# A change to a kernel

A Trainium2 kernel in Tile for eight cores. Each change is traced through the code before it is run; then its result is given, and at the end why.

## The inputs

From the reference program:

~~~python
kernel_name = 'mk_recurrent_d1_jaxref_r8_b58ba0'
_drawn_inputs = setup_float32
def setup_float32(seed: int=0):
    np.random.seed(seed)
    _w = jnp.asarray
    def _L0_attn_setup():
        import jax, jax.numpy as jnp
        import numpy as np
        EMBED_DIM = 256
        NUM_HEADS = 32
        HEAD_DIM = EMBED_DIM // NUM_HEADS
        BATCH = 2
        SEQ_LEN = 256
        key = jax.random.key(0)
        ks = jax.random.split(key, 5)
        scale = 1.0 / np.sqrt(EMBED_DIM)
        x = jax.random.normal(ks[0], (BATCH, SEQ_LEN, EMBED_DIM), dtype=jnp.float32)
        Wq = jax.random.normal(ks[1], (EMBED_DIM, EMBED_DIM), dtype=jnp.float32) * scale
        Wk = jax.random.normal(ks[2], (EMBED_DIM, EMBED_DIM), dtype=jnp.float32) * scale
        Wv = jax.random.normal(ks[3], (EMBED_DIM, EMBED_DIM), dtype=jnp.float32) * scale
        Wo = jax.random.normal(ks[4], (EMBED_DIM, EMBED_DIM), dtype=jnp.float32) * scale
        return {'x': x, 'Wq': Wq, 'Wk': Wk, 'Wv': Wv, 'Wo': Wo}
    _L0_attn_in = _L0_attn_setup()
    def _L0_ffn_setup():
        import jax, jax.numpy as jnp
        import numpy as np
        N_GROUP = 8
        TOPK_GROUP = 3
        TOP_K = 6
        ROUTED_SCALE = 1.0
        key = jax.random.key(0)
        ks = jax.random.split(key, 8)
        B, S, H, I, E = (2, 256, 256, 128, 32)
        SI = 2 * I
        s = 0.02
        return {'hidden_states': jax.random.normal(ks[0], (B, S, H), jnp.float32), 'gate_weight': jax.random.normal(ks[1], (E, H), jnp.float32) * s, 'w1': jax.random.normal(ks[2], (E, I, H), jnp.float32) * s, 'w2': jax.random.normal(ks[3], (E, H, I), jnp.float32) * s, 'w3': jax.random.normal(ks[4], (E, I, H), jnp.float32) * s, 'sw1': jax.random.normal(ks[5], (SI, H), jnp.float32) * s, 'sw2': jax.random.normal(ks[6], (H, SI), jnp.float32) * s, 'sw3': jax.random.normal(ks[7], (SI, H), jnp.float32) * s}
    _L0_ffn_in = _L0_ffn_setup()
    _d = {'L0_attn_x': _L0_attn_in['x'], 'L0_attn_Wq': _L0_attn_in['Wq'], 'L0_attn_Wk': _L0_attn_in['Wk'], 'L0_attn_Wv': _L0_attn_in['Wv'], 'L0_attn_Wo': _L0_attn_in['Wo'], 'L0_ffn_gate_weight': _L0_ffn_in['gate_weight'], 'L0_ffn_w1': _L0_ffn_in['w1'], 'L0_ffn_w2': _L0_ffn_in['w2'], 'L0_ffn_w3': _L0_ffn_in['w3'], 'L0_ffn_sw1': _L0_ffn_in['sw1'], 'L0_ffn_sw2': _L0_ffn_in['sw2'], 'L0_ffn_sw3': _L0_ffn_in['sw3']}
    _x0 = _d['L0_attn_x']
    _d['L0_attn_x'] = jax.random.normal(jax.random.fold_in(jax.random.key(0), 1), (8, 512, 256), dtype=_x0.dtype)
    del _x0
    return _d
def setup_float32(seed=0):
    import zlib
    import numpy as np
    out = dict(_drawn_inputs(seed))
    spreads = {}
    factors = {'L0_attn_Wq': 7.196,
     'L0_attn_Wk': 7.267,
     'L0_attn_Wv': 7.167,
     'L0_attn_Wo': 7.189,
     'L0_ffn_gate_weight': 8.0,
     'L0_ffn_w1': 8.0,
     'L0_ffn_w2': 8.0,
     'L0_ffn_w3': 8.0,
     'L0_ffn_sw1': 7.606,
     'L0_ffn_sw2': 7.551,
     'L0_ffn_sw3': 7.53}
    for name, (base, spread) in spreads.items():
        noise = np.random.default_rng([zlib.crc32(name.encode()), seed]).standard_normal(out[name].shape)
        drawn = base * np.exp(spread * noise) if base else spread * noise
        out[name] = jnp.asarray(drawn.astype(out[name].dtype))
    for name, factor in factors.items():
        out[name] = (out[name] * factor).astype(out[name].dtype)
    return out
def setup_inputs():
    return {k: jnp.asarray(v).astype(jnp.bfloat16) for k, v in setup_float32(0).items()}
~~~

## The kernel

This version passes the check below. Parts that the changes do not touch are left out, as marked.

~~~python
import numpy as np
import concourse.bass as bass
import concourse.tile as tile
from concourse import mybir
from concourse.libnrt import PhysicalAddress
from concourse.masks import make_identity, make_upper_triangular
from concourse.replica_groups import get_dma_mask_from_physical, logical_to_physical_core_id
BF = mybir.dt.bfloat16
F32 = mybir.dt.float32
F32R = mybir.dt.float32r
ALU = mybir.AluOpType
ACT = mybir.ActivationFunctionType
X = mybir.AxisListType.X
GROUPS = [list(range(8))]
ALL = ("core_a", "core_b", "hbm")
def input_shard_spec():
    return {
        "L0_attn_x": (ALL, None, None),
        "L0_ffn_sw1": (ALL, None),
        "L0_ffn_sw2": (ALL, None),
        "L0_ffn_sw3": (ALL, None),
        "L0_attn_Wv": (ALL, None),
    }
ENG = mybir.EngineType
NTANH = 3
NDIRECT = 3
CAP = 128
def kernel(tc: tile.TileContext, ins: dict, outs: list) -> None:
    nc = tc.nc
    with tc.manual_schedule(engines={ENG.PE, ENG.Activation, ENG.DVE, ENG.Pool, ENG.SP}):
        _body(tc, nc, ins, outs[0])
def _body(tc, nc, ins, out):
    from contextlib import ExitStack
    x_d = ins["L0_attn_x"]
    act = nc.scalar.activation
    ISC = float(1.0 / np.sqrt(8.0))
    V, P_, T = nc.vector, nc.gpsimd, nc.tensor
    with ExitStack() as st:
        sb = st.enter_context(tc.sbuf_pool(name="sb", bufs=1))
        wk = st.enter_context(tc.sbuf_pool(name="wk", bufs=3))
        dr = st.enter_context(tc.tile_pool(name="dr", bufs=1, space=bass.MemoryType.DRAM))
        ps_m = st.enter_context(tc.psum_pool(name="ps_m", bufs=1))
        ps_h = st.enter_context(tc.psum_pool(name="ps_h", bufs=2))
        ps_y = st.enter_context(tc.psum_pool(name="ps_y", bufs=1))
        def S(name, shape, dt=BF):
            return sb.tile(shape, dt, name=name)
        gw = S("gw", [32, 256])
        xb = S("xb", [128, 4, 256])
        w1n = S("w1n", [128, 4, 256])
        w3n = S("w3n", [128, 4, 256])
        w2n = S("w2n", [128, 4, 2, 128])
        wq, wkk, wo = [S(n, [128, 2, 256]) for n in ("wq", "wkk", "wo")]
        sw1, sw3, sw2, wv = [S(n, [32, 256]) for n in ("sw1", "sw3", "sw2", "wv")]
        ones = S("ones", [128, 128])
        ident = S("ident", [128, 128])
        identr = S("identr", [128, 128], F32R)
        zer = S("zer", [128, 256])
        scr = S("scr", [128, 1], F32)
        epst = S("epst", [128, 1], F32)
# ... lines 60 to 65 left out
        shT = S("shT", [128, 8, 256])
        s_sb = S("s_sb", [128, 4, 256])
        pieces = [(0, 2), (2, 2)]
        osb = [S(f"osb{i}", [128, n, 256]) for i, (j0, n) in enumerate(pieces)]
        oall = [S(f"oall{i}", [128, 8 - i, n, 256]) for i, (j0, n) in enumerate(pieces)]
        pid = nc.sync.partition_id()
        ld = nc.sync.dma_start
        for j in (0, 2):
            nc.scalar.dma_start(out=xb[:, j : j + 2], in_=x_d[0, :, :].rearrange("(p j) e -> p j e", j=4)[:, j : j + 2])
        nc.scalar.dma_start(out=gw[:], in_=ins["L0_ffn_gate_weight"][:, :])
        w1v = ins["L0_ffn_w1"].rearrange("(c r) i h -> i r c h", r=8)[:, bass.ds(pid, 1)].rearrange("i r c h -> i (r c) h")
        w3v = ins["L0_ffn_w3"].rearrange("(c r) i h -> i r c h", r=8)[:, bass.ds(pid, 1)].rearrange("i r c h -> i (r c) h")
        w2v = ins["L0_ffn_w2"].rearrange("(c r) (k p) i -> p r c k i", r=8, p=128)[:, bass.ds(pid, 1)].rearrange("p r c k i -> p (r c) k i")
        def ldw(ld, a, b):
            ld(out=w1n[:, a:b], in_=w1v[:, a:b])
            ld(out=w3n[:, a:b], in_=w3v[:, a:b])
            for e in range(a, b):
                ld(out=w2n[:, e], in_=w2v[:, e])
        def ldk(t, key):
            ld(out=t[:], in_=ins[key].rearrange("(k p) f -> p k f", p=128))
        ldw(ld, 0, 1)
        ldw(ld, 1, 2)
        ldw(ld, 2, 3)
        for t, key in ((sw1, "L0_ffn_sw1"), (sw3, "L0_ffn_sw3"), (sw2, "L0_ffn_sw2"), (wv, "L0_attn_Wv")):
            ld(out=t[:], in_=ins[key][:, :])
        ldk(wkk, "L0_attn_Wk")
        ldk(wq, "L0_attn_Wq")
        cc = st.enter_context(tc.collective(
            replica_groups=GROUPS, shared_outs=[w[:] for w in [wt, sall] + oall], sems=16))
        V.memset(zer[:], 0.0)
        V.memset(scr[:], 1.0)
        V.memset(ones[:], 1.0)
# ... lines 98 to 102 left out
        iota = S("iota", [128, 256, 2])
        iota1 = S("iota1", [128, 256])
        P_.iota(iota1[:], pattern=[[1, 256]], base=0, channel_multiplier=0, allow_small_or_imprecise_dtypes=True)
        P_.tensor_copy(out=iota[:], in_=iota1[:].unsqueeze(2).to_broadcast([128, 256, 2]))
        P_.tensor_copy(out=identr[:], in_=ident[:])
        slot = S("slot", [128, 1], F32)
        P_.iota(slot[:], pattern=[[0, 1]], base=0, channel_multiplier=1, allow_small_or_imprecise_dtypes=True)
        def warm(n, wps):
            for _ in range(n):
                T.matmul(wps[:], zer[:, 0:128], zer[:], start=True, stop=True)
        rr = [0]
        def hp(shape, dt, name):
            rr[0] += 1
            k = rr[0] % 3
            if k == 0:
                return mp(shape, dt, name)
            return ps_h.tile(shape, dt, name=name, tag=("h1", "h3")[k - 1])
        def cp(eng, o, i):
            if eng is nc.scalar:
                eng.copy(out=o, in_=i)
            else:
                eng.tensor_copy(out=o, in_=i)
        def transposes(blocks, dst, eng, name, alloc=None, shape=None):
            n = len(blocks)
            w = blocks[0].shape[0]
            p = (alloc or hp)([128, n, w], BF, name)
            for q, b in enumerate(blocks):
                T.transpose(p[:, q, :], b, ident[:w, :w])
            cp(eng, dst, p[:].rearrange("p (k j) t -> p k j t", j=shape[2]) if shape else p[:])
        mk = [0, 2]
        def mp(shape, dt, name):
            mk[0] += 1
            if mk[1] == 0:
                return ps_m.tile(shape, dt, name=name, tag="m1")
            if mk[1] == 3:
                return ps_m.tile(shape, dt, name=name, tag="m0") if mk[0] % 2 else ya(shape, dt, name)
            return ps_m.tile(shape, dt, name=name, tag=f"m{mk[0] % mk[1]}")
        def ya(shape, dt, name):
            return ps_y.tile(shape, dt, name=name, tag="ya")
        def yb(shape, dt, name):
            return ps_y.tile(shape, dt, name=name, tag="yb")
        pk = [1]
        def pp(shape, dt, name):
            pk[0] += 1
            return (yb if pk[0] % 2 else mp)(shape, dt, name)
        gT = S("gT", [128, 2, 32])
        xrT = S("xrT", [128, 2, 512])
        def e_xrT(jp):
            transposes([xb[:, j, k * 128 : (k + 1) * 128] for k in range(2) for j in (jp, jp + 1)],
                       xrT[:, :, jp * 128 : jp * 128 + 256].rearrange("p k (j t) -> p k j t", j=2), nc.scalar, f"xrp{jp}",
                       shape=[128, 2, 2, 128])
# ... lines 154 to 165 left out
        def wblocks(c):
            b = [w1n[:, c, k * 128 : (k + 1) * 128] for k in range(2)]
            b += [w3n[:, c, k * 128 : (k + 1) * 128] for k in range(2)]
            return b + [w2n[:, c, k, :] for k in range(2)]
        def weights(c, eng, alloc=None, q0=0):
            transposes(wblocks(c)[q0:], wsend[:, c, q0 * 128 :].rearrange("p (q i) -> p q i", i=128), eng, f"wp{c}", alloc)
        winc = [None] * 6
        def wsendout(c):
            d, src = {0: (wa0, wsend[:, 0, 0:512]), 4: (wb0, wsend[:, 0, 512:768]),
                      5: (sall[:].rearrange("p r q i -> p r (q i)"), ssend[:].rearrange("p q i -> p (q i)"))}.get(
                          c) or (wall[c], wsend[:, c, :])
            winc[c] = cc.remote_dma_broadcast_einops(d, src, remote_sem=cc.sems[c], repeat="R p f -> S p R f")
        def wwait(c):
            dst = {0: wa0, 4: wb0, 5: sall[:]}[c] if c in (0, 4, 5) else wall[c]
            cc.wait_inc(cc.sems[c], winc[c], acquire=[dst])
            if c == 5:
                for a, b in ((0, 4), (6, 8)):
                    P_.tensor_copy(out=shT[:, a:b].rearrange("p q (r i) -> p q r i", r=8),
                                   in_=sall[:, :, a:b].rearrange("p r q i -> p q r i"))
        xc = S("xc", [128, 3, 256], F32)
        P_.tensor_tensor(out=xc[:], in0=xb[:, 1:4, :], in1=mv[:, 1:4, 0:1].to_broadcast([128, 3, 256]),
                         op=ALU.subtract)
# ... lines 188 to 195 left out
        V.tensor_tensor(out=mg[:], in0=gs_ps[:].to_broadcast([128, 4, 32]),
                        in1=mv[:, :, 0:1].to_broadcast([128, 4, 32]), op=ALU.mult)
# ... lines 198 to 212 left out
        w2_ps = ps_m.tile([128, 8, 128], BF, name="w2_ps", tag="m0")
        for q, b in enumerate(wblocks(1)[4:]):
            T.transpose(w2_ps[:, 6 + q, :], b, ident[:])
        def w2_blocks(a, b):
            for q in range(a, b):
                T.transpose(w2_ps[:, q, :], wblocks(2)[q], ident[:])
        w2_blocks(0, 2)
        xnb = S("xnb", [128, 4, 256])
        def e_xnb(j):
            V.tensor_scalar(out=xnb[:, j, :], in0=xb[:, j, :], scalar1=mv[:, j, 0:1], scalar2=rstd[:, j : j + 1],
                            op0=ALU.subtract, op1=ALU.mult)
        nmr = S("nmr", [128, 1], F32)
        L = S("L", [128, 4, 32], F32)
        V.tensor_tensor(out=L[:], in0=lg_ps[:], in1=mg[:], op=ALU.subtract)
        V.reciprocal(out=rstd[:], in_=std[:])
        xnr = S("xnr", [128, 4, 256], F32R)
        xnT = S("xnT", [128, 2, 512])
        P_.tensor_tensor(out=xnr[:, 1:4, :], in0=xc[:], in1=rstd[:, 1:4].unsqueeze(2).to_broadcast([128, 3, 256]),
                         op=ALU.mult)
# ... lines 232 to 234 left out
        V.tensor_reduce(out=gm[:].rearrange("p j g -> p (j g)"),
                        in_=L[:].rearrange("p j (g q) -> p (j g) q", q=4), axis=X, op=ALU.max)
        V.scalar_tensor_tensor(out=nmr[:], in0=mv[:, 1, 0:1], scalar=-1.0, in1=rstd[:, 1:2], op0=ALU.mult, op1=ALU.mult)
# ... lines 238 to 243 left out
        V.tensor_tensor(out=msk[:], in0=gm[:], in1=g8[:, :, 2:3].to_broadcast([128, 4, 8]), op=ALU.is_ge)
        nb = S("nb", [128, 4], F32)
        V.scalar_tensor_tensor(out=nb[:], in0=g8[:, :, 0], scalar=-1.0, in1=rstd[:], op0=ALU.mult, op1=ALU.mult)
        zz = S("zz", [128, 4], F32)
        rank_ps = ps_m.tile([128, 4, 8], F32, name="rank_ps", tag="m1")
# ... lines 249 to 255 left out
        def e_ex(j):
            act(out=ex[:, j, :], in_=L[:, j, :], func=ACT.Exp, bias=nb[:, j : j + 1], scale=rstd[:, j : j + 1],
                accum_out=zz[:, j : j + 1])
# ... lines 259 to 262 left out
        V.tensor_tensor(out=ind[:], in0=gm[:], in1=g8[:, :, 2:3].to_broadcast([128, 4, 8]), op=ALU.is_lt)
        e_xnb(0)
        posb = S("posb", [128, 2, 8, 2])
# ... lines 266 to 270 left out
        pos_d = dr.tile([2, 16, 128], BF, name="pos_d")
        posT = S("posT", [32, 128])
        def e_pos():
            ps = ps_m.tile([32, 128], BF, name="pos_ps", tag="m1")
            T.transpose(ps[:], posb[:].rearrange("p h g j -> p (h g j)"), ident[:])
            V.tensor_copy(out=posT[:], in_=ps[:])
            ld(out=pos_d[:].rearrange("h r t -> (h r) t"), in_=posT[:])
        def pos_all(half, g0=0, g1=8, ld=ld):
            ld(out=Sg[:, half, g0:g1].rearrange("p g j t -> p (g j) t"),
               in_=pos_d[half, 2 * g0 : 2 * g1].partition_broadcast(128))
        def e_Sg(half, g0, g1):
            v = Sg[:, half, g0:g1].rearrange("p g j t -> p (g j t)")
            V.tensor_scalar(out=v, in0=v, scalar1=slot[:, 0:1], scalar2=None, op0=ALU.is_equal)
        def onehots(half, g0, g1):
            V.tensor_tensor(out=Gt[:, half, g0:g1],
                            in0=iota[:, 0:128, :].unsqueeze(1).to_broadcast([128, g1 - g0, 128, 2]),
                            in1=posb[:, half, g0:g1, :].unsqueeze(2).to_broadcast([128, g1 - g0, 128, 2]),
                            op=ALU.is_equal)
# ... lines 289 to 295 left out
        V.tensor_scalar(out=xnr[:, 0, :], in0=xb[:, 0, :], scalar1=mv[:, 0, 0:1], scalar2=rstd[:, 0:1],
                        op0=ALU.subtract, op1=ALU.mult)
# ... lines 298 to 304 left out
        def xr(g):
            return w3n[:, g - 2, :] if g < 6 else w1n[:, g - 6, :]
        x_r = dr.tile([256, 256], BF, name="x_r")
# ... lines 308 to 310 left out
        ce_d = dr.tile([2, 32, 128], BF, name="ce_d")
        cebc = S("cebc", [128, 64, 128])
        def gather(ps, half, onehot_of):
            for k in range(2):
                for jj in range(2):
                    T.matmul(ps[:, k, :], xnb[:, half * 2 + jj, k * 128 : (k + 1) * 128], onehot_of(jj),
                             start=(jj == 0), stop=(jj == 1))
        def prep_x(half, gs, eng=None, alloc=None):
            n = len(gs)
            ps = (alloc or pp)([128, n, 2, 128], F32, "xg_ps")
            for i, g in enumerate(gs):
                gather(ps[:, i], half, lambda jj: Gt[:, half, g, :, jj])
            cp(eng or nc.scalar, xg[:, half * 8 + gs[0] : half * 8 + gs[0] + n], ps[:])
# ... lines 324 to 330 left out
        def e_sel(j):
            V.scalar_tensor_tensor(out=sel[:, j, :], in0=ml[:, j, :], scalar=m8[:, j, 5:6], in1=ex[:, j, :],
                                   op0=ALU.is_ge, op1=ALU.mult, accum_out=ss[:, j : j + 1])
        def e_den(js):
            V.scalar_tensor_tensor(out=den[:, js], in0=zz[:, js], scalar=1e-20, in1=ss[:, js], op0=ALU.mult, op1=ALU.add)
        def e_recip(js):
            V.reciprocal(out=den[:, js], in_=den[:, js])
        def e_comb(js):
            for j in range(js.start, js.stop):
                V.tensor_scalar(out=comb[:, j, :, 0:4], in0=sel[:, j, :].rearrange("p (g q) -> p g q", q=4),
                                scalar1=den[:, j : j + 1], scalar2=None, op0=ALU.mult)
        first, second = slice(0, 2), slice(2, 4)
        e_sel(0)
        e_sel(1)
        e_den(first)
        onehots(1, 0, 2)
        e_recip(first)
        e_comb(first)
        e_sel(2)
        e_sel(3)
        e_den(second)
        P_.tensor_copy(out=xnb[:, 2:4, :], in_=xnr[:, 2:4, :])
        G = S("G", [128, 2, 256], F32R)
        def e_ce(half, eng, alloc=mp):
            tiles = [(half, g) for g in range(8)] + ([(1, 0)] if half == 0 else [])
            n = len(tiles)
            ps = alloc([128, n, 5], F32, "csl_ps")
            for i, (hf, g) in enumerate(tiles):
                for jj in range(2):
                    T.matmul(ps[:, i, :], Gt[:, hf, g, :, jj], comb[:, hf * 2 + jj, g, :],
                             start=(jj == 0), stop=(jj == 1))
            cp(eng, csl[:].rearrange("p h c -> p (h c)")[:, half * 32 : half * 32 + 4 * n].rearrange("p (g q) -> p g q", q=4),
               ps[:, :, 0:4])
            if half:
                cp(eng, ixb[:], ps[:, :, 4])
            if half == 0:
                diag(dg[2], csl[:, 1, 0:4])
        def e_tok():
            for j in range(4):
                P_.iota(comb[:, j, :, 4], pattern=[[0, 8]], base=128 * (j % 2), channel_multiplier=1,
                        allow_small_or_imprecise_dtypes=True)
        def rows_out():
            ld(out=x_r[:].rearrange("(j p) e -> p j e", p=128), in_=xnb[:, 2:4])
        def rows_in(gs):
            P_.tensor_copy(out=ixu[:, gs[0] : gs[-1] + 1], in_=ixb[:, gs[0] : gs[-1] + 1])
            for g in gs:
                P_.indirect_dma_start(out=xr(g), out_offset=None, in_=x_r[:],
                                      in_offset=bass.IndirectOffsetOnAxis(ap=ixu[:, g : g + 1], axis=0))
        def prep_r(gs, alloc=None):
            n = len(gs)
            ps = (alloc or pp)([128, n, 2, 128], BF, "xr_ps")
            for i, g in enumerate(gs):
                for k in range(2):
                    T.transpose(ps[:, i, k, :], xr(g)[:, k * 128 : (k + 1) * 128], ident[:])
            cp(nc.scalar, xg[:, 8 + gs[0] : 8 + gs[0] + n], ps[:])
        def diag(dst, c):
            P_.tensor_tensor(out=dst[:], in0=ident[:].unsqueeze(1).to_broadcast([128, 4, 128]),
                             in1=c.unsqueeze(2).to_broadcast([128, 4, 128]), op=ALU.mult)
        def e_c(g):
            ps = ya([128, 4], F32, "c_ps")
            for jj in range(2):
                T.matmul(ps[:], Gt[:, 0, g, :, jj], comb[:, jj, g, 0:4], start=(jj == 0), stop=(jj == 1))
            cp(V, csl1[:], ps[:])
            diag(dg[1], csl1[:])
        def e_ceT(half, eng, alloc=mp):
            ps = alloc([32, 128], BF, "cT_ps")
            T.transpose(ps[:], csl[:, half], ident[:])
            cp(eng, cT[:, half], ps[:])
            ld(out=ce_d[half], in_=cT[:, half])
            for lo, hi in ((4, 16), (16, 32)) if half else ((8, 12), (12, 16)):
                ld(out=cebc[:, half * 32 + lo : half * 32 + hi, :], in_=ce_d[half, lo:hi, :].partition_broadcast(128))
                if half:
                    pos_all(1, lo // 16 * 4, lo // 16 * 4 + 4)
        def e_ce2():
            nc.scalar.dma_start(out=cebc[:, 16:32, :], in_=ce_d[0, 16:32, :].partition_broadcast(128))
            pos_all(0, 4, 8, nc.scalar.dma_start)
            ldk(wo, "L0_attn_Wo")
            rows_out()
        def e_gate():
            P_.tensor_copy(out=gate[:], in_=zrow[:, 0:1])
            wsendout(2)
        def e_w2():
            cp(V, wsend[:, 2, :].rearrange("p (q i) -> p q i", q=6), w2_ps[:, 0:6])
            mk[0], mk[1] = 1, 2
        def e_w1():
            cp(nc.scalar, wsend[:, 1, 512:768].rearrange("p (q i) -> p q i", q=2), w2_ps[:, 6:8])
            wsendout(1)
            e_tok()
            P_.tensor_copy(out=wk32[:], in_=wkk[:])
            P_.tensor_copy(out=wq32[:], in_=wq[:])
        def e_xnT():
            ps = mp([128, 2, 4, 128], BF, "xnT_ps")
            for k in range(2):
                for j in range(4):
                    T.transpose(ps[:, k, j, :], xnb[:, j, k * 128 : (k + 1) * 128], ident[:])
            cp(V, xnT[:].rearrange("p k (j t) -> p k j t", j=4), ps[:])
        G_ps = yb([128, 2, 256], F32, "G_ps")
        for eb in range(2):
            for n, j in enumerate((1, 2, 3, 0)):
                T.matmul(G_ps[:, eb, :], xnr[:, j, eb * 128 : (eb + 1) * 128], xnr[:, j, :],
                         start=(n == 0), stop=(n == 3))
        M = S("M", [128, 2, 256], F32R)
        ldw(ld, 3, 4)
        A = S("A", [128, 2, 256])
        smax = S("smax", [128, 2], F32)
        gate = S("gate", [128, 1], F32)
        zrow = S("zrow", [128, 2], F32)
        att = {}
        def e_ssend():
            ps = ya([128, 8, 32], BF, "ssp")
            for q in range(8):
                src = (sw1, sw3, sw2, wv)[q // 2]
                T.transpose(ps[:, q, :], src[:, (q % 2) * 128 : (q % 2 + 1) * 128], ident[:32, :32])
            cp(nc.scalar, ssend[:], ps[:])
            wsendout(5)
            pos_all(0, 0, 4, nc.scalar.dma_start)
        def e_M():
            M_ps = yb([128, 2, 256], F32, "M_ps")
            for eb in range(2):
                for k in range(2):
                    T.matmul(M_ps[:, eb, :], G[:, k, eb * 128 : (eb + 1) * 128], wk32[:, k, :],
                             start=(k == 0), stop=(k == 1))
            e_ceT(0, nc.scalar)
            cp(nc.scalar, M[:], M_ps[:])
        def e_S():
            S_ps = yb([128, 2, 256], F32, "S_ps")
            for eb in range(2):
                for k in range(2):
                    T.matmul(S_ps[:, eb, :], wq32[:, k, eb * 128 : (eb + 1) * 128], M[:, k, :],
                             start=(k == 0), stop=(k == 1))
            V.tensor_reduce(out=smax[:], in_=S_ps[:], axis=X, op=ALU.max)
            V.tensor_scalar(out=smax[:], in0=smax[:], scalar1=-ISC, scalar2=None, op0=ALU.mult)
            att["S"] = S_ps
        def e_exp():
            S_ps = att["S"]
            for eb in range(2):
                act(out=A[:, eb, :], in_=S_ps[:, eb, :], func=ACT.Exp, bias=smax[:, eb : eb + 1], scale=ISC,
                    accum_out=zrow[:, eb : eb + 1])
        SH = -1
        def units(g):
            if g == SH:
                return [([shT[:, k, q * 128 : (q + 1) * 128] for k in range(2)],
                         [shT[:, 2 + k, q * 128 : (q + 1) * 128] for k in range(2)],
                         sall[:, :, 4 + q, :]) for q in range(2)]
            r = []
            for q in range(4):
                w = wt[:, g // 2, g % 2 * 4 + q, :]
                r.append(([w[:, k * 128 : (k + 1) * 128] for k in range(2)],
                          [w[:, 256 + k * 128 : 256 + (k + 1) * 128] for k in range(2)], w[:, 512:768]))
            return r
        def weigh(ps, g, half, onehot_of):
            for q in range(4):
                for jj in range(2):
                    j = half * 2 + jj
                    T.matmul(ps[:, q, :], comb[:, j, g, q : q + 1].to_broadcast([128, 128]),
                             onehot_of(jj), start=(jj == 0), stop=(jj == 1))
        def hidden(g, rhs, nk, cbc_of, tanh=False, mid=(), keep=False, pre=(), btw=()):
            us = units(g)
            nu = len(us)
            h1 = ps_h.tile([128, nu, nk], F32, name="h1", tag="h1")
            h3 = ps_h.tile([128, nu, nk], F32, name="h3", tag="h3")
            for q, (a, b, _) in enumerate(us):
                for k in range(2):
                    T.matmul(h1[:, q, :], a[k], rhs[k], start=(k == 0), stop=(k == 1))
            for q, (a, b, _) in enumerate(us):
                if q == 2:
                    for f in btw:
                        f()
                for k in range(2):
                    T.matmul(h3[:, q, :], b[k], rhs[k], start=(k == 0), stop=(k == 1))
            gt = wk.tile([128, nu, nk], BF, name="g", tag="g")
            h = hsb if keep else wk.tile([128, nu, nk], BF, name="h", tag="h")
            if tanh:
                th = wk.tile([128, nu, nk], F32, name="th", tag="th")
                act(out=th[:], in_=h1[:], func=ACT.Tanh, scale=0.5)
                V.scalar_tensor_tensor(out=gt[:], in0=th[:], scalar=1.0, in1=h1[:], op0=ALU.add, op1=ALU.mult)
            else:
                act(out=gt[:], in_=h1[:], func=ACT.Silu)
            for f in pre:
                f()
            cbc = cbc_of()
            for f in mid:
                f()
            if cbc is None:
                V.tensor_tensor(out=h[:], in0=h3[:], in1=gt[:], op=ALU.mult)
                return h, lambda: None
            u = wk.tile([128, nu, nk], BF, name="u", tag="u")
            V.tensor_tensor(out=u[:], in0=h3[:], in1=cbc, op=ALU.mult)
            return h, lambda: V.tensor_tensor(out=h[:], in0=u[:], in1=gt[:], op=ALU.mult)
        ys, yt = [None, None], [None]
        steps = ([(0, 0), (1, 0), (0, 1), (2, 0), (3, 0), (SH, 0), (SH, 1)] + [(g, 0) for g in range(4, 8)]
                 + [(g, 1) for g in range(1, 8)])
        hsb = S("hsb", [128, 2, 256])
        def front(i):
            g, half = steps[i]
            if g == SH:
                return hidden(g, [xnT[:, k, half * 256 : half * 256 + 256] for k in range(2)], 256, lambda: None, keep=half == 1)
            def cbc_of():
                if i < NDIRECT:
                    ps = mp([128, 4, 128], F32, "cb_ps")
                    if i:
                        for q in range(4):
                            T.matmul(ps[:, q, :], ones[:], dg[i][:, q, :], start=True, stop=True)
                    else:
                        weigh(ps, g, half, lambda jj: Gt[:, half, g, :, jj])
                    cb = wk.tile([128, 4, 128], BF, name="cb", tag="cb")
                    act(out=cb[:], in_=ps[:], func=ACT.Copy, scale=0.5 if i < NTANH else 1.0)
                    return cb[:]
                r0 = (half * 8 + g) * 4
                return cebc[:, r0 : r0 + 4, :]
            return hidden(g, [xg[:, half * 8 + g, k, :] for k in range(2)], 128, cbc_of, tanh=i < NTANH,
                          mid=mids.get(i, []), pre=pres.get(i, []), btw=[lambda: e_c(1), lambda: onehots(0, 2, 4), lambda: e_recip(second)] if i == 0 else [])
        ygb = [S(f"ygb{g}", [128, 256]) for g in range(8)]
        def reduce(g, half, h, alloc):
            yg_ps = alloc([128, 256], F32, "yg_ps")
            us = units(g)
            for q in range(4):
                T.matmul(yg_ps[:], h[:, q, :], us[q][2], start=(q == 0), stop=(q == 3))
            yg = ygb[g] if half else wk.tile([128, 256], BF, name="yg", tag="yg")
            cp(nc.scalar, yg[:], yg_ps[:])
            return yg
        def scatter(half, yg, slots, jjs=(0, 1)):
            first = ys[half] is None
            if first and half:
                mk[1] = 1
                b = ps_m.tile([128, 256], F32, name="yl", tag="m1")
                ys[1] = [yb([128, 256], F32, "y")[:], b[:]]
                V.memset(b[:], 0.0)
            elif first:
                y = ya([128, 2, 256], F32, "y")
                ys[0] = [y[:, 0, :], y[:, 1, :]]
                yt[0] = y
            for jj in jjs:
                T.matmul(ys[half][jj], slots(jj), yg, start=first and jj == 0, stop=False,
                         skip_group_check=True)
        def back(i, h):
            g, half = steps[i]
            if g != SH:
                yg = reduce(g, half, h, mp)
                if half == 0 or g >= 1:
                    pend_s.append((i, yg))
                return
            if half == 0:
                shared(half, h)
        def shared(half, h, jjs=(0, 1)):
            us = units(SH)
            for jj in jjs:
                for q in range(2):
                    T.matmul(ys[half][jj], h[:, q, jj * 128 : (jj + 1) * 128], us[q][2], start=False, stop=False,
                             skip_group_check=True)
        def pop_s():
            i, yg = pend_s.pop(0)
            g, half = steps[i]
            do_scatter(g, half, yg, (0,) if half else (0, 1))
            if half:
                pend_j.append((g, yg))
        def pop_j(n):
            for _ in range(n):
                g, yg = pend_j.pop(0)
                do_scatter(g, 1, yg, (1,))
        def do_scatter(g, half, yg, jjs=(0, 1)):
            scatter(half, yg[:], lambda jj: Sg[:, half, g, jj, :], jjs)
        I32 = mybir.dt.int32
        ov = S("ov", [128, 8, 2, 2], F32)
        ovm = S("ovm", [128, 9], F32)
        ovb = S("ovb", [128, 9])
        flag = S("flag", [1, 9], I32)
        def e_over():
            for h in range(2):
                V.scalar_tensor_tensor(out=ov[:, :, h].rearrange("p g j -> p j g"), in0=ind[:, 2 * h : 2 * h + 2, :],
                                       scalar=-2000.0, in1=posb[:, h].rearrange("p g j -> p j g"),
                                       op0=ALU.mult, op1=ALU.add)
            V.tensor_reduce(out=ovm[:, 0:8], in_=ov[:].rearrange("p g h j -> p g (h j)"), axis=X, op=ALU.max)
            V.tensor_reduce(out=ovm[:, 8:9], in_=ovm[:, 0:8], axis=X, op=ALU.max)
            V.tensor_scalar(out=ovb[:], in0=ovm[:], scalar1=127.5, scalar2=None, op0=ALU.is_ge)
        def e_flag():
            ps = mp([1, 9], F32, "flag_ps")
            T.matmul(ps[:], ones[:, 0:1], ovb[:], start=True, stop=True)
            V.tensor_copy(out=flag[:], in_=ps[:])
        def e_load():
            att["flag"] = load_flag(flag[0:1, 8:9])
        def load_flag(f):
            return nc.values_load(f, engines=[ENG.PE, ENG.Activation, ENG.DVE, ENG.Pool, ENG.SP], min_val=0, max_val=128)
        G1, x1, s1 = [S(n, [128, 2, 128]) for n in ("G1", "x1", "s1")]
        gt1, u1, hh1 = [S(n, [128, 4, 128]) for n in ("gt1", "u1", "hh1")]
# ... lines 616 to 619 left out
        def e_hint():
            tc.mark_branch_hint_location("rest", engines=[ENG.PE, ENG.Activation, ENG.DVE, ENG.Pool, ENG.SP])
        def e_rest():
            h1 = ps_h.tile([128, 4, 128], F32, name="h1", tag="h1")
            h3 = ps_h.tile([128, 4, 128], F32, name="h3", tag="h3")
            pm = mp([128, 4, 128], F32, "rest_ps")
            for t in (h1, h3, pm):
                V.tensor_copy(out=t[:, 0, 0:1], in_=zer[:, 0:1])
            pflat = pm[:, 0:2, :].rearrange("p a f -> p (a f)")
            with tc.If(att["flag"] > 0, label="rest"):
                with tc.For_i(0, 8) as g:
                    here = load_flag(flag[0:1, bass.ds(g, 1)])
                    with tc.If(here > 0):
                        V.tensor_copy(out=wsend[:], in_=wt[:].rearrange("p c (k q) f -> p (c k) q f", q=4)
                                      [:, bass.ds(g, 1)].rearrange("p o q f -> p (o q) f"))
                        V.tensor_copy(out=pos1[:], in_=posb[:, :, bass.ds(g, 1), :].rearrange("p h o j -> p h (o j)"))
                        V.tensor_copy(out=comb1[:], in_=comb[:, :, bass.ds(g, 1), 0:4].rearrange("p j o q -> p j (o q)"))
                        for half in range(2):
                            for jj in range(2):
                                V.tensor_scalar(out=G1[:, jj, :], in0=iota[:, 128:256, 0], scalar1=pos1[:, half, jj : jj + 1],
                                                scalar2=None, op0=ALU.is_equal)
                            gather(pm[:, 0:2, :], half, lambda jj: G1[:, jj, :])
                            for jj in range(2):
                                T.matmul(pm[:, 2 + jj, :], G1[:, jj, :], ident[:], start=True, stop=True)
                            cp(nc.scalar, x1[:], pm[:, 0:2, :])
                            cp(nc.scalar, s1[:], pm[:, 2:4, :])
                            for jj in range(2):
                                T.matmul(pm[:, 0, 0:4], G1[:, jj, :], comb1[:, half * 2 + jj, :], start=(jj == 0), stop=(jj == 1))
                            cp(nc.scalar, c1[:], pm[:, 0, 0:4])
                            for k in range(2):
                                T.matmul(h1[:], x1[:, k, :], wsend[:, :, k * 128 : (k + 1) * 128], start=(k == 0), stop=(k == 1))
                            for k in range(2):
                                T.matmul(h3[:], x1[:, k, :], wsend[:, :, 256 + k * 128 : 256 + (k + 1) * 128],
                                         start=(k == 0), stop=(k == 1))
                            act(out=gt1[:], in_=h1[:], func=ACT.Silu)
                            V.tensor_tensor(out=u1[:], in0=h3[:], in1=c1[:].unsqueeze(2).to_broadcast([128, 4, 128]), op=ALU.mult)
                            V.tensor_tensor(out=u1[:], in0=u1[:], in1=gt1[:], op=ALU.mult)
                            for q in range(4):
                                T.matmul(pm[:, q, :], u1[:, q, :], ident[:], start=True, stop=True)
                            cp(nc.scalar, hh1[:], pm[:])
                            for q in range(4):
                                T.matmul(pflat, hh1[:, q, :], wsend[:, q, 512:768], start=(q == 0), stop=(q == 3))
                            cp(nc.scalar, yg1[:], pflat)
                            scatter(half, yg1[:], lambda jj: s1[:, jj, :])
        oinc = []
        def finish(half):
            j0, nt = pieces[half]
            gl = wk.tile([128, nt, 256], BF, name="gl", tag="gl")
            z = wk.tile([128, nt, 256], BF, name="z", tag="z")
            if half == 0:
                act(out=gl[:], in_=yt[0][:], func=ACT.Silu)
                P_.tensor_tensor(out=z[:], in0=gl[:], in1=s_sb[:, 0:2, :], op=ALU.mult)
                P_.tensor_tensor(out=osb[0][:], in0=z[:], in1=xb[:, 0:2, :], op=ALU.add)
            else:
                cols = [slice(0, 128), slice(128, 256)]
                for jj in range(2):
                    for c in cols:
                        act(out=gl[:, jj, c], in_=ys[1][jj][:, c], func=ACT.Silu)
                    for c in cols:
                        V.tensor_tensor(out=z[:, jj, c], in0=gl[:, jj, c], in1=s_sb[:, 2 + jj, c], op=ALU.mult)
                    for c in cols:
                        V.tensor_tensor(out=osb[1][:, jj, c], in0=z[:, jj, c], in1=xb[:, 2 + jj, c], op=ALU.add)
            if half == 0:
                oinc.append(cc.remote_dma_broadcast_einops(
                    oall[0][:], osb[0][:], remote_sem=cc.sems[6], repeat="R p a f -> S p R a f"))
                cc.wait_inc(cc.sems[6], oinc[0], acquire=[oall[0][:]])
            else:
                send_last()
        def route(core, target):
            p, q = logical_to_physical_core_id(core), logical_to_physical_core_id(target)
            return get_dma_mask_from_physical(p, q), PhysicalAddress.from_phys(q)
        def send_last():
            for arm in tc.SwitchCoreId([ENG.Pool], n=128):
                rank = arm.logical % 8
                first = arm.logical - rank
                mask, to = route(arm.logical, first)
                if rank != 0:
                    P_.memset(oall[1][:], 0.0)
                    for jj in range(2):
                        cc.remote_dma(oall[1][:, rank - 1, jj], osb[1][:, jj], remote_sem=cc.sems[7 + jj],
                                      pid=to.pnc, routing_id=arm.pa.rid, dma_engine_mask=mask)
                else:
                    for jj in range(2):
                        inc = sum(bin(route(first + r, first)[0]).count("1") for r in range(1, 8))
                        cc.wait_inc(cc.sems[7 + jj], inc, acquire=[oall[1][:, :, jj]])
        wos = S("wos", [128, 2, 256])
        P = S("P", [128, 2, 256])
        Rt = S("Rt", [128, 2, 256])
        def e_wos():
            V.reciprocal(out=zrow[:], in_=zrow[:])
            for eb in range(2):
                V.tensor_scalar(out=wos[:, eb, :], in0=wo[:, eb, :], scalar1=zrow[:, eb : eb + 1],
                                scalar2=None, op0=ALU.mult)
        def e_P():
            P_ps = yb([128, 2, 256], F32, "P_ps")
            for fb in range(2):
                for k in range(2):
                    T.matmul(P_ps[:, fb, :], A[:, k, fb * 128 : (fb + 1) * 128], wos[:, k, :],
                             start=(k == 0), stop=(k == 1))
            cp(nc.scalar, P[:], P_ps[:])
        def e_R():
            R_ps = mp([128, 2, 256], F32, "R_ps")
            for eb in range(2):
                for k in range(2):
                    T.matmul(R_ps[:, eb, :], shT[:, 6 + k, eb * 128 : (eb + 1) * 128], P[:, k, :], start=(k == 0), stop=(k == 1))
            cp(nc.scalar, Rt[:], R_ps[:])
        def e_s(js):
            n = len(js)
            s_ps = mp([128, n, 256], F32, "s_ps")
            for i, j in enumerate(js):
                for k in range(2):
                    T.matmul(s_ps[:, i, :], xnT[:, k, j * 128 : (j + 1) * 128], Rt[:, k, :],
                             start=(k == 0), stop=(k == 1))
            cp(nc.scalar, s_sb[:, js[0] : js[0] + n, :], s_ps[:])
        def send(c, eng, alloc=mp):
            weights(c, eng, alloc)
            wsendout(c)
        wwait(0)
        wwait(4)
        mids = {0: [lambda: cp(nc.scalar, G[:], G_ps[:])], 2: [e_S]}
        pres = {0: [e_w1]}
        hooks = {
            1: [lambda: prep_x(0, [2, 3], alloc=ya), lambda: prep_x(1, [0, 1], alloc=yb)],
            2: [lambda: wwait(5)],
            3: [e_xnT, e_ce2],
            4: [lambda: prep_x(0, [4, 5], alloc=yb), lambda: send(3, nc.scalar)],
            5: [e_wos, lambda: wwait(2), e_over],
            6: [e_P, lambda: e_ce(1, V), e_flag, lambda: rows_in(range(2, 8))],
            7: [lambda: e_ceT(1, V), lambda: prep_x(0, [6, 7]), lambda: wwait(3)],
            8: [e_R, e_load],
            9: [lambda: e_s([0, 1])],
            10: [e_hint, lambda: prep_r([2, 3])],
            11: [lambda: prep_r([4, 5])],
            14: [lambda: prep_r([6, 7], alloc=ya)],
            15: [lambda: e_s([2])],
        }
        ends = {1: [lambda: e_ce(0, nc.scalar, ya), e_M, e_w2, e_ssend, lambda: wwait(1)], 2: [e_exp, e_gate]}
        late = {
            0: [lambda: onehots(0, 4, 8), lambda: e_comb(second)],
            2: [lambda: e_Sg(0, 0, 4)],
            3: [lambda: onehots(1, 2, 8)],
            6: [lambda: e_Sg(0, 4, 8)],
            11: [lambda: e_Sg(1, 0, 4)],
            13: [lambda: e_Sg(1, 4, 8)],
        }
        mk[1] = 0
        pend_b, pend_s, pend_j = [], [], []
        for i in range(len(steps)):
            h, product = front(i)
            if i == 13:
                finish(0)
            if i == 14:
                mk[0], mk[1] = 0, 3
            for f in hooks.get(i, []):
                f()
            product()
            for f in late.get(i, []):
                f()
            if i == 12:
                do_scatter(0, 1, ygb[0], (0,))
                pend_j.append((0, ygb[0]))
            while len(pend_s) > (2 if i < 4 else 0):
                pop_s()
            while len(pend_b) > (1 if i >= 16 else 0):
                back(*pend_b.pop(0))
            for f in ends.get(i, []):
                f()
            pend_b.append((i, h))
            if i == 12:
                e_rest()
        back(*pend_b.pop(0))
        shared(1, hsb, (0,))
        while pend_s[1:]:
# ... lines 793 to 803 left out
        for jj in range(2):
            (nc.scalar if jj else nc.sync).dma_start(out=ov_[:, 0, 2 + jj], in_=osb[1][:, jj])
        for jj in range(2):
            (nc.scalar if jj else nc.sync).dma_start(out=ov_[:, 1:8, 2 + jj], in_=oall[1][:, :, jj])
~~~

## The check

Each version is built for the chip and then run in the instruction-level simulator with its race detector on. The run must end, and the outputs must be finite and agree with the reference within bounds. A version can fail by a data race, a semaphore race, a deadlock, NaN or inf, wrong values, a read of memory that it has not written, or a refusal by the build. The simulator fills memory that was never written with NaN and refuses most reads of bytes that still belong to an earlier tile. Tile gives a tile its slot at its first write; tiles of one tag take their slots in the order in which the code first writes them, while other ready work may be reordered; a deadlock over slots is found when the kernel is built. The race detector takes semaphore waits and drains, with what follows from them, as order. Queue order serves between TensorE's matmuls and transposes, except in the row-tile case below; on another engine it does not order a compute instruction's write after an earlier compute instruction's read, whatever the distance. It also counts as data races, when nothing orders them, two engines on one PSUM bank and 32-partition quadrant, reads included; two matmuls from different row tiles of one tiling mode into one bank and quadrant; and two Pool instructions in which different Q7 cores both read or both write the same 16 partitions, the cores being counted from each operand's start partition. A wait on an engine's compute instruction covers its earlier compute instructions. Most reads of SBUF or PSUM bytes last written under another tensor's name are refused, padding included.

## Change 1, to the kernel above

~~~diff
--- before.py
+++ after.py
@@ -25,6 +25,7 @@
 NTANH = 3
 NDIRECT = 3
 CAP = 128
+ND = 4
 def kernel(tc: tile.TileContext, ins: dict, outs: list) -> None:
     nc = tc.nc
     with tc.manual_schedule(engines={ENG.PE, ENG.Activation, ENG.DVE, ENG.Pool, ENG.SP}):
@@ -402,6 +403,7 @@
                 if half:
                     pos_all(1, lo // 16 * 4, lo // 16 * 4 + 4)
         def e_ce2():
+            ld(out=y_r[0:1, :], in_=zer[0:1, :])
             nc.scalar.dma_start(out=cebc[:, 16:32, :], in_=ce_d[0, 16:32, :].partition_broadcast(128))
             pos_all(0, 4, 8, nc.scalar.dma_start)
             ldk(wo, "L0_attn_Wo")
@@ -443,7 +445,6 @@
                 T.transpose(ps[:, q, :], src[:, (q % 2) * 128 : (q % 2 + 1) * 128], ident[:32, :32])
             cp(nc.scalar, ssend[:], ps[:])
             wsendout(5)
-            pos_all(0, 0, 4, nc.scalar.dma_start)
         def e_M():
             M_ps = yb([128, 2, 256], F32, "M_ps")
             for eb in range(2):
@@ -541,11 +542,39 @@
             return hidden(g, [xg[:, half * 8 + g, k, :] for k in range(2)], 128, cbc_of, tanh=i < NTANH,
                           mid=mids.get(i, []), pre=pres.get(i, []), btw=[lambda: e_c(1), lambda: onehots(0, 2, 4), lambda: e_recip(second)] if i == 0 else [])
         ygb = [S(f"ygb{g}", [128, 256]) for g in range(8)]
+        y_r = dr.tile([1 + ND * 128, 256], BF, name="y_r")
+        y_base = S("y_base", [128, ND, 2], F32)
+        y_ok = S("y_ok", [128, ND, 2], F32)
+        y_idx = S("y_idx", [128, ND, 2], mybir.dt.uint32)
+        def y0b(g):
+            return w2n[:, g].rearrange("p k i -> p (k i)") if g < 3 else w1n[:, 2]
+        def y_index():
+            pos = posb[:, 0, 0:ND, :]
+            P_.iota(y_base[:], pattern=[[128, ND], [0, 2]], base=1, channel_multiplier=0, allow_small_or_imprecise_dtypes=True)
+            P_.tensor_tensor(out=y_base[:], in0=y_base[:], in1=pos, op=ALU.add)
+            P_.tensor_scalar(out=y_ok[:], in0=pos, scalar1=127.5, scalar2=None, op0=ALU.is_lt)
+            P_.tensor_tensor(out=y_idx[:], in0=y_base[:], in1=y_ok[:], op=ALU.mult)
+        def y_out(gs):
+            for g in gs:
+                ld(out=y_r[1 + g * 128 : 1 + (g + 1) * 128, :], in_=y0b(g))
+        def y_tok(g):
+            return cebc[:, 4 * g : 4 * g + 4, :].rearrange("p (j a) t -> p j (a t)", j=2)
+        def y_in(gs):
+            for g in gs:
+                for jj in range(2):
+                    P_.indirect_dma_start(out=y_tok(g)[:, jj, :], out_offset=None, in_=y_r[:],
+                                          in_offset=bass.IndirectOffsetOnAxis(ap=y_idx[:, g, jj : jj + 1], axis=0))
+        y_s = [S(f"y_s{i}", [128, 2, 256], F32) for i in range(2)]
+        def y_add(eng, g):
+            eng.tensor_tensor(out=y_s[g % 2][:], in0=y_tok(0) if g == 1 else y_s[(g - 1) % 2][:], in1=y_tok(g), op=ALU.add)
         def reduce(g, half, h, alloc):
             yg_ps = alloc([128, 256], F32, "yg_ps")
             us = units(g)
             for q in range(4):
                 T.matmul(yg_ps[:], h[:, q, :], us[q][2], start=(q == 0), stop=(q == 3))
+            if half == 0 and g < ND:
+                cp(nc.scalar, y0b(g), yg_ps[:])
+                return None
             yg = ygb[g] if half else wk.tile([128, 256], BF, name="yg", tag="yg")
             cp(nc.scalar, yg[:], yg_ps[:])
             return yg
@@ -556,10 +585,6 @@
                 b = ps_m.tile([128, 256], F32, name="yl", tag="m1")
                 ys[1] = [yb([128, 256], F32, "y")[:], b[:]]
                 V.memset(b[:], 0.0)
-            elif first:
-                y = ya([128, 2, 256], F32, "y")
-                ys[0] = [y[:, 0, :], y[:, 1, :]]
-                yt[0] = y
             for jj in jjs:
                 T.matmul(ys[half][jj], slots(jj), yg, start=first and jj == 0, stop=False,
                          skip_group_check=True)
@@ -567,16 +592,22 @@
             g, half = steps[i]
             if g != SH:
                 yg = reduce(g, half, h, mp)
-                if half == 0 or g >= 1:
+                if (half == 0 and g >= ND) or (half and g >= 1):
                     pend_s.append((i, yg))
                 return
             if half == 0:
                 shared(half, h)
         def shared(half, h, jjs=(0, 1)):
             us = units(SH)
+            first = ys[half] is None
+            if first:
+                y = ya([128, 2, 256], F32, "y")
+                ys[0] = [y[:, 0, :], y[:, 1, :]]
+                yt[0] = y
             for jj in jjs:
                 for q in range(2):
-                    T.matmul(ys[half][jj], h[:, q, jj * 128 : (jj + 1) * 128], us[q][2], start=False, stop=False,
+                    T.matmul(ys[half][jj], h[:, q, jj * 128 : (jj + 1) * 128], us[q][2],
+                             start=first and jj == 0 and q == 0, stop=False,
                              skip_group_check=True)
         def pop_s():
             i, yg = pend_s.pop(0)
@@ -667,9 +698,11 @@
             gl = wk.tile([128, nt, 256], BF, name="gl", tag="gl")
             z = wk.tile([128, nt, 256], BF, name="z", tag="z")
             if half == 0:
-                act(out=gl[:], in_=yt[0][:], func=ACT.Silu)
-                P_.tensor_tensor(out=z[:], in0=gl[:], in1=s_sb[:, 0:2, :], op=ALU.mult)
-                P_.tensor_tensor(out=osb[0][:], in0=z[:], in1=xb[:, 0:2, :], op=ALU.add)
+                ysum = y_s[ND % 2]
+                V.tensor_tensor(out=ysum[:], in0=y_s[(ND - 1) % 2][:], in1=yt[0][:], op=ALU.add)
+                act(out=gl[:], in_=ysum[:], func=ACT.Silu)
+                V.tensor_tensor(out=z[:], in0=gl[:], in1=s_sb[:, 0:2, :], op=ALU.mult)
+                V.tensor_tensor(out=osb[0][:], in0=z[:], in1=xb[:, 0:2, :], op=ALU.add)
             else:
                 cols = [slice(0, 128), slice(128, 256)]
                 for jj in range(2):
@@ -742,9 +775,10 @@
             1: [lambda: prep_x(0, [2, 3], alloc=ya), lambda: prep_x(1, [0, 1], alloc=yb)],
             2: [lambda: wwait(5)],
             3: [e_xnT, e_ce2],
-            4: [lambda: prep_x(0, [4, 5], alloc=yb), lambda: send(3, nc.scalar)],
+            4: [lambda: prep_x(0, [4, 5], alloc=yb), lambda: send(3, nc.scalar), y_index, lambda: y_out([0, 1]),
+                lambda: y_in([0, 1])],
             5: [e_wos, lambda: wwait(2), e_over],
-            6: [e_P, lambda: e_ce(1, V), e_flag, lambda: rows_in(range(2, 8))],
+            6: [e_P, lambda: e_ce(1, V), e_flag, lambda: rows_in(range(2, 8)), lambda: y_out([2, 3]), lambda: y_in([2, 3])],
             7: [lambda: e_ceT(1, V), lambda: prep_x(0, [6, 7]), lambda: wwait(3)],
             8: [e_R, e_load],
             9: [lambda: e_s([0, 1])],
@@ -756,19 +790,19 @@
         ends = {1: [lambda: e_ce(0, nc.scalar, ya), e_M, e_w2, e_ssend, lambda: wwait(1)], 2: [e_exp, e_gate]}
         late = {
             0: [lambda: onehots(0, 4, 8), lambda: e_comb(second)],
-            2: [lambda: e_Sg(0, 0, 4)],
             3: [lambda: onehots(1, 2, 8)],
             6: [lambda: e_Sg(0, 4, 8)],
+            10: [lambda: y_add(V, 1)],
             11: [lambda: e_Sg(1, 0, 4)],
+            12: [lambda: y_add(P_, 2), lambda: y_add(P_, 3)],
             13: [lambda: e_Sg(1, 4, 8)],
         }
         mk[1] = 0
         pend_b, pend_s, pend_j = [], [], []
         for i in range(len(steps)):
             h, product = front(i)
-            if i == 13:
+            if i == 14:
                 finish(0)
-            if i == 14:
                 mk[0], mk[1] = 0, 3
             for f in hooks.get(i, []):
                 f()
~~~

### Trace

1. The diff, in order.
- `ND = 4`: a constant.
- `e_ce2`: a new SP DMA writes row 0 of `y_r` from `zer`.
- `e_ssend`: drops `pos_all(0, 0, 4, ...)`, so `Sg[:, 0, 0:4]` loses its load.
- New helpers: DRAM `y_r` [513, 256]; SBUF `y_base`, `y_ok`, `y_idx` [128, 4, 2]; two `y_s` [128, 2, 256] F32. `y0b` reuses `w2n[:, 0..2]` and `w1n[:, 2]`. `y_tok` reuses `cebc[:, 0:16]`.
- `reduce`: for half 0 and g < 4, writes `y0b(g)` instead of a `yg` tile.
- `scatter` loses the half-0 allocation of `ya`; `shared` gains it, with a start flag.
- `back`: half-0 groups below 4 are no longer pended.
- `finish(0)`: adds `y_s` to `yt[0]` on Vector; two ops move from Pool to Vector.
- Tables: hooks 4 and 6 and late 10 and 12 gain calls; late 2 loses `e_Sg(0, 0, 4)`; `finish(0)` moves from i=13 to i=14.

2. Loop timing. `while len(pend_b) > (1 if i >= 16 else 0): back(...)` has threshold 0 below 16, and the append follows. So trip i runs `back` of step i-1. Steps: 0 (0,0), 1 (1,0), 2 (0,1), 3 (2,0), 4 (3,0), 5 and 6 shared, 7..10 groups 4..7, 11..17 half 1. Hooks run before `back` in a trip. `y0b` is written for g=0 in trip 1, g=1 in trip 2, g=2 in trip 4, g=3 in trip 5.

3. Does `y_out` read rows before they are made? `y_out([0, 1])` is in hooks of trip 4, after trips 1 and 2. `y_out([2, 3])` is in hooks of trip 6, and g=3 was copied at the end of trip 5. All four rows are in program order first, so Tile draws real read-after-write edges.

4. Are the `y0b` bytes free? `w2n[:, 0]` and `w2n[:, 1]` are weight blocks 0 and 1. `wwait(4)` before the loop uses `winc[4]`, so block 0's w2 part was sent earlier. Block 1's w2 transposes are printed ahead of the loop. `w2n[:, 2]` and `w1n[:, 2]` feed `w2_ps[:, 0:6]`, which `e_w2` copies at the end of trip 1, before the trip 4 and 5 writes; some of the `w2_blocks` calls are in left-out lines. `send(3)` reads chunk 3 only. `xr(g)` uses `w3n` and `w1n[:, 0]`, `w1n[:, 1]`, so `w1n[:, 2]` meets nothing. Types and widths fit: 256 bf16 columns.

5. Are the `cebc` rows free? `y_tok(0)` and `y_tok(1)` are rows 0 to 7. `e_ceT(0)` loads only 8:16, `e_ce2` 16:32, and half 1 starts at 36; steps 0, 1 and 2 take the `i < NDIRECT` branch. Rows 8:16 are read in `front(3)` and `front(4)` through `r0 = 8` and 12. `y_in([2, 3])` overwrites them in trip 6, later in program order. The name stays `cebc`.

6. Gather indices. `y_base` = 1 + 128g, plus `posb`, times `y_ok`. A token at slot 0 of group 0 gives row 1; slot 127 of group 3 gives 512, the last of 513 rows. A slot of 128 or more gives 0, the zero row, and `e_rest` serves it. What of tokens outside the group? The lines that build `posb` are left out. `onehots` compares with 0..127, the rest arm with 128..255, and `e_over` subtracts 2000 where `ind` is set before the maximum; that points to a large positive code, so `is_lt` gives 0. Integers this small are exact in F32, so the uint32 output is exact.

7. Is unwritten DRAM read? `y_in([0, 1])` names `in_=y_r[:]` while rows 257..512 are unwritten. The rows fetched are 0 (written in trip 3 by `ld(out=y_r[0:1, :], in_=zer[0:1, :])`) and 1..256 (`y_out([0, 1])`). A check that took the whole operand would object; one that follows the indices would not. This is a remaining risk. Trip 6's `y_out([2, 3])` writes `y_r` after the earlier gathers read it: write-after-read on one tile, tracked. The Trainium skill's DMA page says only a completion semaphore orders DMAs that depend on each other; these cross SP and Pool and Tile supplies that wait.

8. Values of the row. `h` already carries the combining weight, with 0.5 for the tanh steps, so `yg_ps` is weighted. Token tile jj takes `y_idx[:, g, jj]`, matching `posb[:, half, g, jj]`. The sum: `y_s[1]` = tok0 + tok1; `y_s[0]` = `y_s[1]` + tok2; `y_s[1]` = `y_s[0]` + tok3. `finish` reads `y_s[(4 - 1) % 2]` = `y_s[1]` and writes `y_s[0]`. Groups 0 to 3 are each counted once, and 4 to 7 by scatter.

9. Same-engine hazards on Pool. Add 3 writes `y_s[1]`, which add 2 read. Add 3 also reads `y_s[0]` that add 2 wrote, so its read-after-write wait covers add 2's read. All operands start at partition 0, so each Q7 core keeps its own 16 partitions. No PSUM operand reaches Pool.

10. PSUM of `y`. `shared(0, h)` runs in trip 6 and takes `ya` (2048 bytes, one bank). The earlier `ya` tiles in the printed lines (`c_ps`, trip 1's prep, `csl_ps`, `ssp`) have their readers by trip 1. Only jj=0, q=0 has `start`; per the Trainium skill's PSUM page, `first_mm` clears the whole bank's bits over the written quadrants, so jj=1, q=0 overwrites and the rest add. Group 4 is pended in trip 8 and scattered in trip 9, after the start. `ys[0]` is never None at a scatter, and `ys[1]` is set in trip 12 before `shared(1, ...)`.

11. Is `finish(0)` late enough and is `ya` released in time? Step 10's `yg` is pended in trip 11 and popped in trip 12, with `e_rest` ending that trip. `finish(0)` at trip 14 precedes `mk[0], mk[1] = 0, 3` and the hook `prep_r([6, 7], alloc=ya)`, so `y` has its last reader before `ya` is taken anew. `mp` counts are unchanged, since `reduce` still allocates.

12. Operands of `finish(0)`: Vector reads one SBUF and one PSUM tensor, legal; then SBUF-only ops of equal shapes. Vector waits on PE matmuls of trip 12 and Pool adds of late 12; ACT then Silu. Nothing earlier waits on these, so no cycle shows.

13. Removed pair: `pos_all(0, 0, 4)` and `e_Sg(0, 0, 4)` go together; `do_scatter` for half 0 now has g ≥ 4, whose load is in `e_ce2` and compare in late 6. No reader of `Sg[:, 0, 0:4]` remains. Half 1 is untouched.

14. Queue cycles. In trip 4 Pool waits for SP's `y_out`, which waits for ACT copies of trips 1 and 2. In trip 6 SP waits for Pool's trip-4 gathers. All point backwards. SBUF growth is about 4.1 KiB; the total cannot be formed from the printed lines.

15. Weighing. No fault was followed to a failure. The riskiest new access is the gather from `y_r[:]` with part of it unwritten; `y_idx` limited to rows 0..256 by the base and `is_lt` closes it. Unseen `posb` lines and space come next. The forecast is a pass.

Verdict before the run: it passes the check (chance of passing: 77 in 100).

### Result

The version was refused by the build.

~~~text
AssertionError: tensor_tensor on nc.gpsimd: an integer mult needs in0, in1 and out of one dtype, got dt.float32, dt.float32 and dt.uint32 (neuron-cc: NCC_EBIR028 "Integer TensorTensor operation mult requires matching dtypes for all operands"); convert first, or use nc.vector.tensor_tensor
~~~

## Trying a fix

The message refuses an integer `mult` on `nc.gpsimd` whose in0, in1 and out are float32, float32 and uint32. These are `y_base`, `y_ok` and `y_idx` in the last line of `y_index`, which change 1 adds: the first two are declared F32, the third `mybir.dt.uint32`. Step 6 of the trace argues only that the values are exact; the build refuses the mix whatever the values. A repair on Pool can form the product in one dtype and convert it separately. `y_base` has no reader after the product, so it can hold it, and a Pool `tensor_copy` can fill `y_idx`, as `rows_in` does for `ixu`. The message also offers `nc.vector`, but that would put a Vector instruction between Pool's work and Pool's gathers. No other printed `tensor_tensor` writes an integer tile.

~~~diff
--- before.py
+++ after.py
@@ -554,5 +554,6 @@
             P_.tensor_tensor(out=y_base[:], in0=y_base[:], in1=pos, op=ALU.add)
             P_.tensor_scalar(out=y_ok[:], in0=pos, scalar1=127.5, scalar2=None, op0=ALU.is_lt)
-            P_.tensor_tensor(out=y_idx[:], in0=y_base[:], in1=y_ok[:], op=ALU.mult)
+            P_.tensor_tensor(out=y_base[:], in0=y_base[:], in1=y_ok[:], op=ALU.mult)
+            P_.tensor_copy(out=y_idx[:], in_=y_base[:])
         def y_out(gs):
             for g in gs:
~~~

All three operands of the product are now float32, and the copy only converts whole numbers from 0 to 512. Both instructions start at partition 0 on Pool, so each Q7 core keeps its partitions, and no new tile is made. The build stopped early, so later faults may be hidden: SBUF space, the gather from a partly unwritten `y_r`, and the left-out `posb` lines. These weigh moderately; a pass is more likely than not. Chance of passing: 71 in 100.

The patched version was refused by the build.

~~~text
ValueError: Not enough space for pool "wk" with 25.5 kb per partition, max_allocated=0 in MemoryType.SB. There was 23.0625 kb per partition left
Pool allocated at kernel.py:41
~~~

### A second try, on top of the first

The first fault is gone: the build now passes `y_index` and shows a space fault that it hid. Pool `wk` needs 25.5 kb per partition and 23.0625 kb are left, a shortage of 2.4375 kb. The printed tags of `wk` give 25.5: `g`, `h`, `u`, `cb`, `gl` and `z` at 1 kb, `th` at 2, `yg` at 0.5, times three slots. Change 1 added about 4.1 kb to `sb`: two `y_s` tiles of 2 kb and three index tiles of 32 bytes. So the `y_s` line sets it off. Storing both in bf16 would free only 2 kb. The `th` slots are 2 kb of float32 each and serve only steps 0 to 2, while `y_s` is first written in trip 10. Taking `y_s` from that tag frees 4 kb and keeps float32.

~~~diff
--- before.py
+++ after.py
@@ -566,5 +566,5 @@
                     P_.indirect_dma_start(out=y_tok(g)[:, jj, :], out_offset=None, in_=y_r[:],
                                           in_offset=bass.IndirectOffsetOnAxis(ap=y_idx[:, g, jj : jj + 1], axis=0))
-        y_s = [S(f"y_s{i}", [128, 2, 256], F32) for i in range(2)]
+        y_s = [wk.tile([128, 2, 256], F32, name=f"y_s{i}", tag="th") for i in range(2)]
         def y_add(eng, g):
             eng.tensor_tensor(out=y_s[g % 2][:], in0=y_tok(0) if g == 1 else y_s[(g - 1) % 2][:], in1=y_tok(g), op=ALU.add)
~~~

With 4 kb back, 27.0625 kb stand against 25.5. Slots are given at the first write, so the three `th` tiles come first, then `y_s[1]` in trip 10 and `y_s[0]` in trip 12, into slots whose last readers are long past. Both sums are written whole before being read. Still untested are the gather from a partly unwritten `y_r`, the order of the new DMAs and the left-out `posb` lines, so a race or a refused read remains possible. Chance of passing: 70 in 100.

The patched version passed the check.

The run confirms both cures together, of the dtype refusal and of the space shortage; neither hunk was run alone to a pass, and the patched version was not run on a chip. It gives up nothing of the change and adds one small Pool copy. That the product runs from 0 to 512 rests partly on the left-out `posb` lines. Another place to mend the first fault is Vector, which the message itself names.

## Why change 1 failed

The build's rule, known from its first message, is that an integer mult in a Pool `tensor_tensor` takes one dtype throughout; an integer output alone makes it integer. The second rule is capacity: pool `wk` must fit into what `sb` leaves. Before the change no printed `tensor_tensor` wrote an integer tile, and without the new tiles about 27.2 kb would have been left for `wk`. Both are refusals by the build.

On a chip. The build refuses this version, so no program exists and nothing reaches a chip.

The trace in hindsight. Step 6 went wrong. It visited the exact operation and closed it with "Integers this small are exact in F32, so the uint32 output is exact." That answers what value arrives, not whether Pool accepts two float inputs with an integer output in one `tensor_tensor`. Step 9 then checked Pool work for order, start partitions and PSUM, not for dtypes. The kernel's own pattern was a clue: `rows_in` fills its gather index with `P_.tensor_copy`.

Step 14 counted the SBUF growth rightly and left the total open, and step 15 named space among the risks but let it pass. That doubt was justified. The code showed a way to avoid the growth: the `th` slots have the needed size and are idle after step 2.

The worry in step 7, a gather from a partly written `y_r`, did not come true: the patched version keeps `in_=y_r[:]` and passes. The loop timing in step 2 recounts correctly.

To carry over. When a change adds a Pool `tensor_tensor` whose output is an integer tile, compare the dtypes of `in0`, `in1` and `out` before its values: a mult of two float tiles into `uint32` is refused. The conversion can go into a separate `tensor_copy`, or the instruction to Vector. When a change adds large SBUF tiles and the total cannot be formed, look for slots that are idle by then.
